# A change to a kernel

A Trainium2 kernel in raw Bass. Each change is traced through the code before it is run; then its result is given, and at the end why.

## The inputs

From the reference program:

~~~python
kernel_name = 'mk_seq_preln_d2_jaxref_r8_5db1d4'
~~~

The reference program's inputs, by name, type and shape:

~~~text
L0_attn_x: float32 [4, 512, 256]
L0_attn_Wq: float32 [256, 256]
L0_attn_bq: float32 [256]
L0_attn_Wkv: float32 [32, 256]
L0_attn_bkv: float32 [32]
L0_ffn_gate_w: float32 [2, 256]
L0_ffn_w_gate: float32 [2, 1024, 256]
L0_ffn_w_up: float32 [2, 1024, 256]
L0_ffn_w_down: float32 [2, 256, 1024]
L1_attn_W_xproj: float32 [48, 256]
L1_attn_W_dt: float32 [256, 32]
L1_attn_b_dt: float32 [256]
L1_attn_A_log: float32 [256, 8]
L1_attn_D_param: float32 [256]
L1_ffn_gate_w: float32 [64, 256]
L1_ffn_w_gate: float32 [64, 256, 176]
L1_ffn_w_up: float32 [64, 256, 176]
L1_ffn_w_down: float32 [64, 176, 256]
L1_ffn_sh_gate: float32 [352, 256]
L1_ffn_sh_up: float32 [352, 256]
L1_ffn_sh_down: float32 [256, 352]
~~~

## The kernel

This version passes the check below. Parts that the changes do not touch are left out, as marked.

~~~python
from contextlib import ExitStack
import concourse.bass as bass
from concourse import mybir
F32 = mybir.dt.float32
U32 = mybir.dt.uint32
I32 = mybir.dt.int32
ALU = mybir.AluOpType
ACT = mybir.ActivationFunctionType
AX = mybir.AxisListType.X
P = 128
B, L, D = 4, 512, 256
N = B * L
J = L // P
K = D // P
H, HD = 16, 16
QKV = D + 2 * HD
FF = 1024
HALF = FF // 512
S0 = J + 1
SLOTS = S0 * P
STEPS = S0 * HALF
NS = 8
R = D // 8
GROUP = 2
GROUPS = K * NS // GROUP
C_ON_VECTOR = (B - 2, B - 1)
E, CAP, TOPK, F1 = 64, 64, 6, 176
FC = F1 // 2
PAIRS = E // 2
RING = 8
RING_IN_BIG = 5
ROW_RING = 8
# ... lines 33 to 39 stand in the diff
LN = 3 * J + 3 + 3 * NEWTON
AT_DIFF, AT = J + 4, J + 9
RT_SEL, RT_DIFF, RT = 10, 11, 22
LOG1P = [0.999999995, -0.49999904, 0.33330004, -0.249545589, 0.196781173, -0.153118631, 0.106142647,
# ... lines 44 to 50 stand in the diff
    def __init__(self, slots):
        self.slots, self.k, self.wide = slots, 0, False
    def next(self, uses=1):
        k = self.k
        self.free_at = k - (0 if self.wide else 1)
        self.wide = uses > 1
        self.k += uses
        return k % self.slots, k
    def so_far(self):
        return self.k
def wait_from_one(eng, sem, count):
    if not isinstance(count, int) or count > 0:
        eng.wait_ge(sem, count)
def wait_apart(eng, passed, *waits):
    for sem, value in waits:
        wait_from_one(eng, sem, value)
    if any(not isinstance(v, int) for _, v in waits):
        eng.sem_inc(passed, 1)
def build(nc, x, wq_t, bq, wkv_t, bkv, gate0, wg0_t, wu0_t, wd0_t, wx_t, wdt_t, b_dt, a_log, d_par,
          gate1_t, wg1, wu1, wd1, shg_t, shu_t, shd_t, out):
    with ExitStack() as ctx:
        def sb(name, shape, dt=F32):
            return ctx.enter_context(nc.sbuf_tensor(name, shape, dt))
        def ps(name):
            return ctx.enter_context(nc.psum_tensor(name, [P, 512], F32))
        def sem(name):
            return ctx.enter_context(nc.semaphore(name))
        x_res = sb("x_res", [P, B * J, D])
        ident = sb("ident", [P, P])
        before_me = sb("before_me", [P, P])
        ones = sb("ones", [P, P])
        tok_local = sb("tok_local", [P, J])
# ... lines 83 to 89 stand in the diff
        big = sb("big", [P, 2 * K * 2 * FF + 2 * 8 * D])
        gu0 = big[:, 0:2 * K * 2 * FF].rearrange("p (e k g f) -> p e k g f", e=2, k=K, g=2)
        dn0 = big[:, 2 * K * 2 * FF:].rearrange("p (e c d) -> p e c d", e=2, c=8)
        front_sizes = dict(xn_f=J * D, front_t=K * S0 * P, xn_t=K * J * P, act_buf=4 * 512, mix=J * D, xs=S0 * D)
        front_area = sb("front_area", [P, sum(front_sizes.values())])
        in_front, start = {}, 0
        for name, size in front_sizes.items():
            in_front[name] = front_area[:, start:start + size]
# ... lines 98 to 100 left out
        for q in range(RING):
            area, n = (big, q) if q < RING_IN_BIG else (front_area, q - RING_IN_BIG)
# ... lines 103 to 132 left out
        xs = in_front["xs"].rearrange("p (s d) -> p s d", s=S0)
        sig = sb("sig", [P, 2, 512])
        xf = sb("xf", [P, J, XW])
        back_t = sb("back_t", [P, K, J, P])
        y_fm = back_t[:].rearrange("p k j t -> p k (j t)")
        x_dbl = sb("x_dbl", [R + 2 * NS, L])
        bc = sb("bc", [P, 2 * NS, L])
        sp_z = sb("sp_z", [P, K, L])
        hsh_t = sb("hsh_t", [P, 3, L])
# ... lines 142 to 148 stand in the diff
        hs = sb("hs", [P, 2, GROUP, L])
        y_half = sb("y_half", [P, L])
        sc = sb("sc", [P, J, E])
        sc66 = sb("sc66", [P, J, E + 2])
# ... lines 153 to 164 stand in the diff
            at[0] += n
            return area[:, at[0] - n:at[0]]
        ids_t = carve(E)
        xg = [carve(XW) for _ in range(ROW_RING)]
        xg_t = carve(2 * K * P).rearrange("p (s k t) -> p s k t", s=2, k=K)
# ... lines 170 to 188 stand in the diff
        w_ssm_loaded = sem("w_ssm_loaded")
        w_tail_loaded = sem("w_tail_loaded")
        pool_consts = sem("pool_consts")
        dve_consts = sem("dve_consts")
        a_ready = sem("a_ready")
        scratch_clear = sem("scratch_clear")
# ... lines 195 to 197 left out
        misc_moved = sem("misc_moved")
# ... lines 199 to 229 left out
        gate_steps = sem("gate_steps")
        gate_exp = sem("gate_exp")
        scores_copied = sem("scores_copied")
# ... lines 233 to 238 stand in the diff
        xg_loaded = [sem(f"xg_loaded{i}") for i in range(ROW_RING)]
        xg_turned = sem("xg_turned")
        xgt_ready = sem("xgt_ready")
        gu1_filled = sem("gu1_filled")
        tanh1_ready = sem("tanh1_ready")
        silu1_steps = sem("silu1_steps")
        h1_ready = sem("h1_ready")
        h1_turned = sem("h1_turned")
# ... lines 247 to 254 stand in the diff
                 ("B", "ssm_delta", 0), ("F", "ffn", 1),
                 ("B", "ssm", 0), ("A", "attn_qkv"),
                 ("F", "ffn", 2), ("B", "ssm", 1), ("B", "ssm_delta", 1), ("F", "ffn", 3), ("B", "ssm", 2),
                 ("A", "attn_score"), ("F", "ffn", 4), ("B", "ssm", 3), ("A", "attn_add"),
                 ("F", "ffn", 5), ("B", "ssm", 4), ("A", "route_gate"), ("F", "ffn", 6), ("B", "ssm", 5),
                 ("F", "ffn", 7), ("A", "route_slots"), ("B", "ssm", 6),
                 ("F", "ffn", 8), ("B", "ssm", 7), ("F", "ffn", 9),
                 ("B", "ssm_skip"), ("R", "rounds", 1), ("B", "ssm_out"), ("F", "ffn_tail"), ("B", "gates_in"),
                 ("R", "rounds", 2), ("B", "gates"), ("B", "places"), ("B", "shared", 0), ("L", "rounds", 0),
# ... lines 264 to 269 left out
        MISCS = dict(attn_qkv=J, route_slots=1, ssm_proj=1 + K, gates=1, shared_out=2)
# ... lines 271 to 274 left out
        def run(eng, stages, skips=()):
            def turn_of(batch, sides):
                for side, name, s in order:
                    if side not in sides:
                        continue
                    for ring, uses, mine in skips:
                        if name not in mine and in_stage(uses, name, s):
                            ring.next(uses[name])
                    if name in stages:
                        stages[name](batch + AHEAD[side], s)
            batches = {"A": range(B), "F": range(B), "B": range(B), "R": range(B - 1), "L": [B - 1],
                       "N": range(B)}
            for turn_no in range(-2, B):
                turn_of(turn_no, [side for side in AHEAD if turn_no + AHEAD[side] in batches[side]])
# ... lines 289 to 299 left out
        def _(sp):
            _, misc, _, _ = rings()
# ... lines 302 to 304 left out
            sp.dma_start(x_res[:, 0:J, :], xv[:, 0:J, :]).then_inc(x_loaded[0], 16)
            sp.dma_start(w_qkv[:, :, 0:D], wq_t.rearrange("(k p) n -> p k n", p=P)).then_inc(w_attn_loaded, 16)
            sp.dma_start(w_qkv[:, :, D:QKV], wkv_t.rearrange("(k p) n -> p k n", p=P)).then_inc(w_attn_loaded, 16)
            sp.dma_start(b_qkv[:, 0:D], row(bq, D)).then_inc(w_attn_loaded, 16)
            sp.dma_start(b_qkv[:, D:QKV], row(bkv, 2 * HD)).then_inc(w_attn_loaded, 16)
            sp.dma_start(g0_row[:].rearrange("p e d -> p (e d)"),
                         row(gate0.rearrange("e d -> (e d)"), 2 * D)).then_inc(w_attn_loaded, 16)
# ... lines 312 to 316 left out
            for b in range(1, B):
                sp.dma_start(x_res[:, b * J:(b + 1) * J, :], xv[:, b * J:(b + 1) * J, :]).then_inc(x_loaded[b], 16)
# ... lines 319 to 328 left out
            def ffn_load(b, _):
                wait_apart(sp, passed["sp"], (rows_sorted, (b + 1) * 16 * J))
                wait_apart(sp, passed["sp"], (x_after_ffn, b * J))
                sp.dma_start(xs, sorted_dram.rearrange("(s p) d -> p s d", p=P)).then_inc(sorted_loaded, 16)
            def ffn_out(b, _):
                wait_apart(sp, passed["sp"], (down_moved, (b + 1) * S0))
                wait_apart(sp, passed["sp"], (yt_loaded, b * 16 * J))
                sp.dma_start(ysorted_dram.rearrange("(s p) d -> p s d", p=P), xs).then_inc(ys_stored, 16)
            def ssm_proj(b, _):
                _, use = misc.next(1 + K)
                wait_apart(sp, passed["sp"], (misc_moved, use + 1))
                sp.dma_start(bc_dram, x_dbl[R:R + 2 * NS, :]).then_inc(bc_stored, 16)
                wait_apart(sp, passed["sp"], (bc_stored, (b + 1) * 16))
                wait_apart(sp, passed["sp"], (hc_ready, b * GROUPS))
                sp.dma_start(bc[:].rearrange("p n l -> p (n l)"),
                             bc_dram.rearrange("(o n) l -> o (n l)", o=1).broadcast_to([P, 2 * NS * L])
                             ).then_inc(bc_loaded, 16)
            def places(b, _):
# ... lines 347 to 357 stand in the diff
                elif isinstance(p, int) and p < RING:
                    sp.wait_ge(x_after_ffn, B * J)
                else:
                    wait_apart(sp, passed["sp"], (down1_filled, p - RING + 1))
# ... lines 362 to 364 left out
                                 ).then_inc(pair_loaded[q % RING], 16)
                sp.dma_start(dn1[q % RING], wd1.rearrange("(n e) (c p) d -> p n (e c) d", e=2, p=FC)[:, p, :, :]
                             ).then_inc(pair_loaded[q % RING], 16)
# ... lines 368 to 388 stand in the diff
            nc.gpsimd.affine_select(out=ident[:], in_=ident[:], compare_op=ALU.not_equal, fill=1.0, base=0,
                                    pattern=[[-1, P]], channel_multiplier=1).then_inc(pool_consts, 1)
            nc.gpsimd.affine_select(out=before_me[:], in_=ones[:], compare_op=ALU.is_gt, fill=0.0, base=0,
# ... lines 392 to 412 stand in the diff
                for j in range(J):
                    pool.indirect_dma_start(sorted_dram, bass.IndirectOffsetOnAxis(slot_new[:, j:j + 1], 0),
                                            xn_f[:, j, :], None).then_inc(rows_sorted, 16)
            def ffn_out(b, _):
                wait_apart(pool, passed["pool"], (slot_kept, (b + 1) * 2), (ys_stored, (b + 1) * 16))
                for j in range(J):
                    pool.indirect_dma_start(xs[:, j, :], None, ysorted_dram,
                                            bass.IndirectOffsetOnAxis(slot_idx[:, j:j + 1], 0)).then_inc(yt_loaded, 16)
            def ssm_delta(b, c):
                pool.wait_ge(z_steps, (b * K + c + 1) * ZS)
                tt(sp_z[:, c, :], delta[:, c, :], y_fm[:, c, :], ALU.mult).then_inc(du_ready, 1)
# ... lines 424 to 426 left out
            def ssm_skip(b, _):
                xn = xf[:, :, 0:D]
                tt(xn, xn, d_row[:].unsqueeze(1).broadcast_to([P, J, D]), ALU.mult).then_inc(skip_steps, 1)
                pool.wait_ge(skip_steps, b * 2 + 1)
                xb = x_res[:, bass.ds(b * J, J), :]
                tt(xb, xb, xn, ALU.add).then_inc(skip_steps, 1)
            def delta_b(b, g):
# ... lines 434 to 436 left out
                tt(hs[:, g % 2, :, :], sp_z[:, c, :].unsqueeze(1).broadcast_to([P, GROUP, L]), bc[:, n0:n0 + GROUP, :],
                   ALU.mult).then_inc(dbu_ready, 1)
            def ssm(b, g):
                if g + 1 < GROUPS:
                    delta_b(b, g + 1)
                if b not in C_ON_VECTOR:
                    pool.wait_ge(scanned, b * GROUPS + g + 1)
                    n0 = NS + g % (NS // GROUP) * GROUP
                    tt(hs[:, g % 2, :, :], hs[:, g % 2, :, :], bc[:, n0:n0 + GROUP, :], ALU.mult
                       ).then_inc(hc_ready, 1)
            def gates(b, _):
                wait_apart(pool, passed["pool"], (gate_steps, (b + 1) * GT))
                nc.gpsimd.tensor_copy(xf[:, :, D:XW], sc66[:, :, 0:E]).then_inc(scores_copied, 1)
            def fetch(p):
                pool.indirect_dma_start(xg[p % ROW_RING], None, table,
                                        bass.IndirectOffsetOnAxis(idx_get[:, p:p + 1], 0)
                                        ).then_inc(xg_loaded[p % ROW_RING], 16)
# ... lines 454 to 479 stand in the diff
            expert_of, gu_use, h_use = {}, {}, {}
            def transposes(blocks, *ready):
                slot, use = turn.next()
                wait_apart(pe, passed["pe"], (turn_moved, use - 1), *ready)
                for col, rows, width, src in blocks:
                    mm = pe.transpose(turn_ps[slot][0:width, col:col + rows], src, ident[0:rows, 0:rows])
                mm.then_inc(turn_filled, 1)
            def turn_tiles(src, tiles):
                for j0 in range(0, tiles, 2):
# ... lines 489 to 491 left out
            def attn_turn(b, _):
                if b == 0:
                    pe.wait_ge(pool_consts, 10)
                    pe.wait_ge(w_attn_loaded, 16 * 5)
                pe.wait_ge(ln_steps[0], (b + 1) * LN)
                turn_tiles(xn_f, J)
            def attn_qkv(b, _):
                for j in range(J):
                    _, use = misc.next()
                    wait_from_one(pe, misc_moved, use)
                    for k in range(K):
                        mm = pe.matmul(misc_ps[:, 0:QKV], xn_attn_t[:, k, j, :], w_qkv[:, k, :],
                                       start=(k == 0), stop=(k == K - 1))
                    mm.then_inc(misc_filled, 1)
            def route_slots(b, _):
                pe.wait_ge(route_steps, b * RT + RT_SEL)
                _, use = misc.next()
                wait_from_one(pe, misc_moved, use)
                pe.matmul(misc_ps[:, 0:J], before_me[:], rt[:, 6, 0:J], start=True, stop=True)
                pe.matmul(misc_ps[:, J:2 * J], ones[:], rt[:, 6, 0:J], start=True, stop=True).then_inc(misc_filled, 1)
            def ffn_in(b, _):
                if b == 0:
                    pe.wait_ge(w_ffn_loaded, 16 * 6)
                wait_apart(pe, passed["pe"], (route_steps, (b + 1) * RT))
# ... lines 516 to 519 left out
            def gate_up(b, s):
                j, half = s // HALF, s % HALF
                slot, use = gu.next()
                gu_use[s] = use
                wait_from_one(pe, gu_used, gu.free_at)
                for g, bank in ((0, gate_ps[slot]), (1, up_ps[slot])):
                    for k in range(K):
                        mm = pe.matmul(bank[:], xs_t[:, k, j, :],
                                       gu0[:, expert_of[j], k, g, half * 512:(half + 1) * 512],
                                       start=(k == 0), stop=(k == K - 1))
                mm.then_inc(gu_filled, 1)
# ... lines 531 to 534 left out
            def down(b, s):
                j, half = s // HALF, s % HALF
                pe.wait_ge(turn_moved, h_use[s] + 1)
                if half == 0:
                    wait_from_one(pe, down_moved, b * S0 + j)
                for c in range(4):
                    mm = pe.matmul(down_ps[:, 0:D], h0_t[:, s % 2, c * P:(c + 1) * P],
# ... lines 542 to 559 left out
            def ssm_proj(b, _):
                _, use = misc.next()
                pe.wait_ge(misc_moved, use)
                for k in range(K):
                    mm = pe.matmul(misc_ps[0:R + 2 * NS, :], w_x[:, k, :], y_fm[:, k, :],
# ... lines 565 to 580 left out
            def gates(b, _):
                _, use = misc.next()
                pe.wait_ge(misc_moved, use)
                for j in range(J):
                    for k in range(K):
                        mm = pe.matmul(misc_ps[:, j * E:(j + 1) * E], back_t[:, k, j, :], w_g1[:, k, :],
                                       start=(k == 0), stop=(k == K - 1))
                mm.then_inc(misc_filled, 1)
            def places(b, _):
                transposes([(j * P, P, E, marked[:, j, 0:E]) for j in range(J)], (top_steps, (b + 1) * TOP))
            def shared(b, m):
                rows = SH_ROWS[m]
                slot, use = gu.next(2 if m == 2 else 1)
                pe.wait_ge(gu_used, gu.free_at)
                for g, bank in ((0, gate_ps[slot]), (1, up_ps[slot])):
                    for k in range(K):
                        mm = pe.matmul(bank[0:rows, :], w_sh[:, k, g, m * P:m * P + rows], y_fm[:, k, :],
                                       start=(k == 0), stop=(k == K - 1))
                    if g == 1 or m == 2:
                        mm.then_inc(gu_filled, 1)
            def shared_out(b, _):
                pe.wait_ge(gu_used, gu.so_far())
                for j0 in range(0, J, 2):
                    _, use = misc.next()
                    pe.wait_ge(misc_moved, use)
                    for jj in range(2):
                        for m, rows in enumerate(SH_ROWS):
                            mm = pe.matmul(misc_ps[:, jj * D:(jj + 1) * D],
                                           hsh_t[0:rows, m, (j0 + jj) * P:(j0 + jj + 1) * P],
                                           w_shd[0:rows, m, :], start=(m == 0), stop=(m == 2))
                    mm.then_inc(misc_filled, 1)
            def tables(b, _):
                pe.wait_ge(ids_steps, 3)
# ... lines 614 to 618 left out
            def turn_rows(p, slot, count):
                pe.wait_ge(xg_loaded[slot], 16 * count)
                wait_from_one(pe, xgt_ready, p)
                for k in range(K):
                    mm = pe.transpose(turn_ps[0][:, k * P:(k + 1) * P], xg[slot][:, k * P:(k + 1) * P], ident[:])
                mm.then_inc(xg_turned, 1)
            def gate_up1(p, q, i):
                pe.wait_ge(pair_loaded[q % RING], 48 * (i * (ROW_RING // RING) + q // RING + 1))
                pe.wait_ge(xgt_ready, p + 1)
                wait_from_one(pe, h1_ready, p - 1)
                for k in range(K):
                    for e in range(2):
                        mm = pe.matmul(gate_ps[q % 2][e * CAP:(e + 1) * CAP, 0:FSH],
                                       xg_t[:, q % 2, k, e * CAP:(e + 1) * CAP], gu1[q % RING][:, e * K + k, :],
                                       start=(k == 0), stop=(k == K - 1))
                mm.then_inc(gu1_filled, 1)
            def turn_h1(p, par):
                pe.wait_ge(h1_ready, p + 1)
                wait_from_one(pe, h1t_ready, p)
                for c in range(2):
                    mm = pe.transpose(turn_ps[1][0:FC, c * P:(c + 1) * P], h1[:, par, c * FC:(c + 1) * FC], ident[:])
                mm.then_inc(h1_turned, 1)
            def down1(p, slot):
                par = slot % 2
                pe.wait_ge(h1t_ready, p + 1)
                wait_from_one(pe, yo_halves, 2 * (p - 1))
                for c in range(2):
                    for e in range(2):
                        mm = pe.matmul(y_ps[par][e * CAP:(e + 1) * CAP, 0:D],
                                       h1_t[:, par, c, e * CAP:(e + 1) * CAP], dn1[slot % RING][:, e * 2 + c, :],
                                       start=(c == 0), stop=(c == 1))
                mm.then_inc(down1_filled, 1)
            def pair(p, q, i):
                gate_up1(p, q, i)
                if not isinstance(p, int) or p + 1 < PAIRS:
                    turn_rows(p + 1, (q + 1) % ROW_RING, i + 1 if q + 1 < ROW_RING else i + 2)
                if not isinstance(p, int) or p >= 1:
                    turn_h1(p - 1, (q - 1) % 2)
                if not isinstance(p, int) or p >= 2:
                    down1(p - 2, (q - 2) % ROW_RING)
            turn_rows(0, 0, 1)
            run_pairs(pe, pair)
# ... lines 661 to 666 stand in the diff
            turn, misc, gu, _ = rings()
            def move_turned(out_ap, of_bank):
                slot, use = turn.next()
                act.wait_ge(turn_filled, use + 1)
                nc.scalar.copy(out_ap, of_bank(turn_ps[slot])).then_inc(turn_moved, 1)
            def move_tiles(dst, tiles):
                for j0 in range(0, tiles, 2):
                    w = min(2, tiles - j0)
                    move_turned(dst[:, :, j0:j0 + w, :],
# ... lines 676 to 686 left out
            def half_tanh(rows, uses):
                slot, use = gu.next(uses)
# ... lines 689 to 694 left out
            def move_y(b, j):
                act.wait_ge(down_filled, b * S0 + j + 1)
                nc.scalar.copy(xs[:, j, :], down_ps[:, 0:D]).then_inc(down_moved, 1)
# ... lines 698 to 711 left out
            def ssm_proj(b, _):
# ... lines 713 to 715 left out
                nc.scalar.copy(x_dbl[:], misc_ps[0:R + 2 * NS, :]).then_inc(misc_moved, 1)
            def ssm_exp(b, _):
                act.wait_ge(z_ready, (b + 1) * K)
                nc.scalar.activation(sp_e, sp_z[:], ACT.Abs).then_inc(sp_funcs, 1)
                act.wait_ge(sp_funcs, b * 2 + 1)
                nc.scalar.activation(sp_e, sp_e, ACT.Exp, scale=-1.0).then_inc(sp_funcs, 1)
            def ssm(b, g):
# ... lines 723 to 727 left out
                    act.wait_ge(dve_consts, 1)
                wait_from_one(act, scanned, b * GROUPS + max(g - 1, 0))
                for n in range(GROUP):
# ... lines 731 to 737 stand in the diff
                move_tiles(back_t, J)
            def gates(b, _):
                _, use = misc.next()
                act.wait_ge(misc_moved, use + 1)
                nc.scalar.activation(sc[:], sc[:], ACT.Exp).then_inc(gate_exp, 1)
            def places(b, _):
# ... lines 744 to 763 left out
            def pair(p, q, i):
                act.wait_ge(gu1_filled, p + 1)
                wait_from_one(act, h1_ready, p - 1)
                nc.scalar.activation(sig1[:, q % 2, :], gate_ps[q % 2][:, 0:F1], ACT.Tanh, scale=0.5
                                     ).then_inc(tanh1_ready, 1)
                if not isinstance(p, int) or p + 1 < PAIRS:
                    move_rows(p + 1, (q + 1) % 2)
                if not isinstance(p, int) or p >= 1:
                    move_h1(p - 1, (q - 1) % 2)
# ... lines 773 to 778 stand in the diff
            tt, ts, stt = nc.vector.tensor_tensor, nc.vector.tensor_scalar, nc.vector.scalar_tensor_tensor
            reduce, recip = nc.vector.tensor_reduce, nc.vector.reciprocal
            def wide(ap, n):
                return ap.unsqueeze(2).broadcast_to([P, ap.shape[1], n])
            def norm(n, b, dst):
                s, w, mv = ln_steps[n], ln_w[n], ln_mv[n]
                for j in range(J):
                    nc.vector.bn_stats(ln_st[n][:, j, :], x_res[:, b * J + j, :]).then_inc(s, 1)
                wait_apart(dve, passed["dve"], (s, b * LN + J))
# ... lines 788 to 790 left out
                ts(w[:, 0, :], mv[:, :, 1], EPS, None, ALU.add).then_inc(s, 1)
                dve.wait_ge(s, b * LN + 2 * J + 1)
                v, t, r = (w[:, row, :] for row in range(3))
                ts(t.bitcast(I32), v.bitcast(I32), 1, None, ALU.logical_shift_right).then_inc(s, 1)
                dve.wait_ge(s, b * LN + 2 * J + 2)
                ts(r.bitcast(I32), t.bitcast(I32), -1.0, float(HALF_EXPONENT), ALU.mult, ALU.add).then_inc(s, 1)
                for step in range(NEWTON):
                    dve.wait_ge(s, b * LN + 2 * J + 3 + 3 * step)
                    tt(t, r, r, ALU.mult).then_inc(s, 1)
                    dve.wait_ge(s, b * LN + 2 * J + 4 + 3 * step)
                    stt(out=t, in0=t, scalar=-0.5, in1=v, op0=ALU.mult, op1=ALU.mult).then_inc(s, 1)
                    dve.wait_ge(s, b * LN + 2 * J + 5 + 3 * step)
                    stt(out=r, in0=t, scalar=1.5, in1=r, op0=ALU.add, op1=ALU.mult).then_inc(s, 1)
                dve.wait_ge(s, b * LN + 2 * J + 3 + 3 * NEWTON)
                for j in range(J):
                    ts(dst[:, j, 0:D], x_res[:, b * J + j, :], mv[:, j, 0:1], r[:, j:j + 1],
                       ALU.subtract, ALU.mult).then_inc(s, 1)
            def attn_in(b, _):
                if b == 0:
                    dve.wait_ge(x_loaded[0], 16)
                    dve.wait_ge(pool_consts, 10)
                elif b == 1:
                    for loaded in x_loaded[1:]:
                        dve.wait_ge(loaded, 16)
                wait_from_one(dve, rows_sorted, b * 16 * J)
                norm(0, b, xn_f)
# ... lines 817 to 823 stand in the diff
                    tt(q_buf[:, j, :], misc_ps[:, 0:D], b_qkv[:, 0:D], ALU.add).then_inc(attn_steps, 1)
                    tt(kv[:, j, :], misc_ps[:, D:QKV], b_qkv[:, D:QKV], ALU.add).then_inc(misc_moved, 1)
                dve.wait_ge(misc_moved, use + 1)
            w4 = mix.rearrange("p j (h d) -> p j h d", h=H)
            score, best, diff, ex, den, rec, prob = (att_s[:, r, :] for r in range(7))
            def attn_score(b, _):
# ... lines 830 to 832 left out
                tt(w4, q4, k4, ALU.mult).then_inc(attn_steps, 1)
                dve.wait_ge(attn_steps, b * AT + J + 1)
                reduce(score, mix.rearrange("p j (h d) -> p (j h) d", h=H), AX, ALU.add).then_inc(attn_steps, 1)
                dve.wait_ge(attn_steps, b * AT + J + 2)
                reduce(best, score.unsqueeze(2), AX, ALU.max).then_inc(attn_steps, 1)
                dve.wait_ge(attn_steps, b * AT + J + 3)
                tt(diff, score, best, ALU.subtract).then_inc(attn_steps, 1)
            def attn_add(b, _):
                v4 = kv[:, :, HD:2 * HD].unsqueeze(2).broadcast_to([P, J, H, HD])
                dve.wait_ge(attn_exp, b + 1)
                reduce(den, ex.unsqueeze(2), AX, ALU.add).then_inc(attn_steps, 1)
# ... lines 844 to 846 left out
                tt(prob, ex, rec, ALU.mult).then_inc(attn_steps, 1)
                dve.wait_ge(attn_steps, b * AT + J + 7)
                tt(w4, v4, prob.rearrange("p (j h) -> p j h", j=J).unsqueeze(3).broadcast_to([P, J, H, HD]),
                   ALU.mult).then_inc(attn_steps, 1)
                dve.wait_ge(attn_steps, b * AT + J + 8)
                xb = x_res[:, bass.ds(b * J, J), :]
                tt(xb, xb, mix, ALU.add).then_inc(attn_steps, 1)
                wait_apart(dve, passed["dve"], (attn_steps, (b + 1) * AT))
            def route_gate(b, _):
# ... lines 856 to 867 left out
                tt(rt[:, 6, 0:J], lg[:, :, 1], lg[:, :, 0], ALU.is_gt).then_inc(s, 1)
                dve.wait_ge(s, b * RT + 9)
                tt(rt[:, 2, :].rearrange("p (j e) -> p j e", e=2), lg, wide(best, 2), ALU.subtract).then_inc(s, 1)
            def route_slots(b, _):
# ... lines 872 to 874 left out
                reduce(rt[:, 4, 0:J], ex, AX, ALU.add).then_inc(s, 1)
# ... lines 876 to 879 left out
                tt(rt[:, 5, J:2 * J], rt[:, 4, J:2 * J], rt[:, 5, 0:J], ALU.mult).then_inc(s, 1)
                _, use = misc.next()
                dve.wait_ge(misc_filled, use + 1)
                nc.vector.tensor_copy(rt[:, 7, :], misc_ps[:, 0:2 * J]).then_inc(misc_moved, 1)
                dve.wait_ge(misc_moved, use + 1)
                nc.vector.tensor_tensor_scan(rt[:, 8, 0:J], ones[:, 0:J], rt[:, 7, J:2 * J], 0.0,
                                             ALU.mult, ALU.add).then_inc(s, 1)
                tt(rt[:, 9, 0:J], rt[:, 7, 0:J], rt[:, 7, J:2 * J], ALU.subtract).then_inc(s, 1)
# ... lines 888 to 895 left out
            def silu(rows, dst, uses):
                slot, use = gu.next(uses)
# ... lines 898 to 914 left out
            def ffn_out(b, _):
# ... lines 916 to 925 left out
            def ssm_proj(b, _):
# ... lines 927 to 936 left out
            def ssm_delta(b, c):
# ... lines 938 to 945 left out
                stt(out=d, in0=sp_z[:, c, :], scalar=0.0, in1=d, op0=ALU.max, op1=ALU.add).then_inc(s, 1)
            def ssm(b, g):
                flat = "p n l -> p (n l)"
# ... lines 949 to 951 left out
                nc.vector.tensor_tensor_scan(buf.rearrange(flat), d_a[:, g % 2, :, :].rearrange(flat),
                                             buf.rearrange(flat), 0.0, ALU.mult, ALU.add).then_inc(scanned, 1)
                if b in C_ON_VECTOR:
                    n0 = NS + g % (NS // GROUP) * GROUP
                    dve.wait_ge(scanned, b * GROUPS + g + 1)
                    tt(buf, buf, bc[:, n0:n0 + GROUP, :], ALU.mult).then_inc(hc_ready, 1)
# ... lines 958 to 960 left out
            def add_up(b, g):
                c, quarter = g // (NS // GROUP), g % (NS // GROUP)
                dve.wait_ge(hc_ready, b * GROUPS + g + 1)
                if quarter == 0:
                    tt(y_fm[:, c, :], hs[:, g % 2, 0, :], hs[:, g % 2, 1, :], ALU.add).then_inc(group_summed, 1)
                else:
                    dve.wait_ge(group_summed, b * GROUPS + g)
                    tt(y_half[:], hs[:, g % 2, 0, :], hs[:, g % 2, 1, :], ALU.add).then_inc(sum_steps, 1)
                    dve.wait_ge(sum_steps, b * (GROUPS - K) + g - c)
                    tt(y_fm[:, c, :], y_fm[:, c, :], y_half[:], ALU.add).then_inc(group_summed, 1)
# ... lines 971 to 973 left out
            def ssm_out(b, _):
# ... lines 975 to 977 left out
                xb = x_res[:, bass.ds(b * J, J), :]
                tt(xb, xb, y_tok, ALU.add).then_inc(x_after_ssm, 1)
                wait_apart(dve, passed["dve"], (x_after_ssm, b + 1))
            def gates_in(b, _):
                norm(3, b, xf)
            def gates(b, _):
# ... lines 984 to 989 left out
                tt(sc[:], lg, wide(sc_s[:, 0, :], E), ALU.subtract).then_inc(misc_moved, 1)
                dve.wait_ge(gate_exp, b + 1)
                reduce(sc_s[:, 1, :], sc[:], AX, ALU.add).then_inc(s, 1)
# ... lines 993 to 996 left out
                tt(sc66[:, :, 0:E], sc[:], wide(sc_s[:, 2, :], E), ALU.mult).then_inc(s, 1)
                wait_apart(dve, passed["dve"], (s, (b + 1) * GT))
            def places(b, _):
# ... lines 1000 to 1004 left out
                dve.wait_ge(s, b * TOP + J)
                nc.vector.memset(top[:, :, TOPK:TOPK + 1], -1.0).then_inc(s, 1)
                nc.vector.memset(top[:, :, TOPK + 1:TOPK + 2], -2.0).then_inc(s, 1)
                wait_apart(dve, passed["dve"], (s, b * TOP + J + 2))
                for j in range(J):
# ... lines 1010 to 1017 stand in the diff
                if m == 0:
                    dve.wait_ge(turn_moved, values_turned[b])
                first, last = m * ROUNDS // 3, (m + 1) * ROUNDS // 3
                for r in range(first, last):
                    nc.vector.max(keep[:, 8 * r:8 * r + 8], work[:]).then_inc(s, 1)
                    dve.wait_ge(s, b * RD + 2 * r + 1)
                    nc.vector.match_replace(out=work[:], in_to_replace=keep[:, 8 * r:8 * r + 8], in_values=work[:],
                                            imm_value=0.0).then_inc(s, 1)
                    dve.wait_ge(s, b * RD + 2 * r + 2)
                if last == ROUNDS:
                    nc.vector.tensor_copy(work[:, 0:CAP], keep[:]).then_inc(s, 1)
                    dve.wait_ge(s, (b + 1) * RD)
            def shared(b, m):
                silu(SH_ROWS[m], hsh_t[0:SH_ROWS[m], m, :], 2 if m == 2 else 1)
            def shared_out(b, _):
# ... lines 1033 to 1073 stand in the diff
                s = sig1[:, par, :]
                dve.wait_ge(tanh1_ready, p + 1)
                stt(out=s, in0=s, scalar=1.0, in1=gate_ps[par][:, 0:F1], op0=ALU.add, op1=ALU.mult
                    ).then_inc(silu1_steps, 1)
                dve.wait_ge(silu1_steps, p + 1)
# ... lines 1079 to 1088 stand in the diff
    from concourse.bass_utils import run_bass_kernel_spmd
    def arr(name, *axes):
        a = np.asarray(inputs[name])
        return np.ascontiguousarray(a.transpose(axes) if axes else a)
    arrays = {
        "x": arr("L0_attn_x").reshape(N, D),
# ... lines 1095 to 1100 left out
        "b_dt": np.ascontiguousarray(arr("L1_attn_b_dt").reshape(K, P).T), "a_log": arr("L1_attn_A_log"), "d_par": arr("L1_attn_D_param"),
        "gate1_t": arr("L1_ffn_gate_w", 1, 0),
        "wg1": arr("L1_ffn_w_gate"), "wu1": arr("L1_ffn_w_up"), "wd1": arr("L1_ffn_w_down"),
        "shg_t": arr("L1_ffn_sh_gate", 1, 0), "shu_t": arr("L1_ffn_sh_up", 1, 0),
        "shd_t": arr("L1_ffn_sh_down", 1, 0),
    }
# ... lines 1107 to 1113 stand in the diff
~~~

## The check

Each version is built for the chip and then run in the instruction-level simulator with its race detector on. The run must end, and the outputs must be finite and agree with the reference within bounds. A version can fail by a data race, a semaphore race, a deadlock, NaN or inf, wrong values, a read of memory that it has not written, or a refusal by the build. The simulator fills memory that was never written with NaN and refuses most reads of bytes that still belong to an earlier tile.

## Change 1, to the kernel above

~~~diff
--- before.py
+++ after.py
@@ -33,7 +33,12 @@
 FSH = 2 * F1
 SH_ROWS = [128, 128, FSH - 256]
 XW = D + E
-ROWS = N + CAP
+EMPTY = E * CAP
+PER_TOKEN = 8
+TABLE_ROWS = N + EMPTY // PER_TOKEN
+PART_ROWS = PER_TOKEN * N + EMPTY
+YO_RING = 4
+TILES = B * J
 EPS = 1e-5
 HALF_EXPONENT = 0x5F3759DF
 NEWTON = 3
@@ -44,7 +49,7 @@
          -0.0570642008, 0.019907161, -0.00325637848]
 ZS = len(LOG1P) + 1
 GT = 4
-TOP = 2 * J + 3
+TOP = 2 * J + 6
 ROUNDS = CAP // 8
 RD = 2 * ROUNDS + 1
 class Ring:
@@ -83,7 +88,8 @@
         last_slot = sb("last_slot", [P, J])
         tok_value = sb("tok_value", [P, B * J])
         tile_thr = sb("tile_thr", [1, S0])
-        place_no = sb("place_no", [CAP, CAP])
+        slot_no = sb("slot_no", [E, CAP])
+        zeros = sb("zeros", [P, XW])
         w_qkv = sb("w_qkv", [P, K, QKV])
         b_qkv = sb("b_qkv", [P, QKV])
         g0_row = sb("g0_row", [P, 2, D])
@@ -142,7 +148,6 @@
         sp_e = hsh_t[:, 0:K, :]
         io_buf = sb("io_buf", [P, J * D])
         y_tok = io_buf[:].rearrange("p (j d) -> p j d", j=J)
-        o_sb = y_tok
         q_buf = y_tok
         delta = sb("delta", [P, K, L])
         d_a = sb("d_a", [P, 2, GROUP, L])
@@ -153,12 +158,14 @@
         sc_s = sb("sc_s", [P, 3, J])
         top = sb("top", [P, J, 8])
         marked = sb("marked", [P, J, E + 2])
+        chosen = sc
+        nth = y_half[:, 0:J * E].rearrange("p (j e) -> p j e", j=J)
         work = sb("work", [CAP, CAP + L])
         keep = sb("keep", [CAP, CAP])
         ids = sb("ids", [CAP, 2, CAP])
         ids_z = sb("ids_z", [CAP, CAP])
         idx_get = sb("idx_get", [P, PAIRS], U32)
-        idx_add = sb("idx_add", [CAP, E], U32)
+        idx_put = sb("idx_put", [P, PAIRS], U32)
         area = bc[:].rearrange("p n l -> p (n l)")
         at = [0]
         def carve(n):
@@ -170,19 +177,24 @@
         sig1 = carve(2 * F1).rearrange("p (s f) -> p s f", s=2)
         h1 = carve(2 * F1).rearrange("p (s f) -> p s f", s=2)
         h1_t = carve(4 * P)[0:FC, :].rearrange("p (s c t) -> p s c t", s=2, c=2)
-        yo = carve(2 * D).rearrange("p (s d) -> p s d", s=2)
-        clear = carve(XW)
+        yo = carve(YO_RING * D).rearrange("p (s d) -> p s d", s=YO_RING)
+        part_size = TOPK * D
+        parts = [mem[:, n * part_size:(n + 1) * part_size] for mem, count in ((big, 8), (front_area, 5), (area, 3))
+                 for n in range(count)]
         gate_ps = [ps("gate_ps0"), ps("gate_ps1")]
         up_ps = [ps("up_ps0"), ps("up_ps1")]
         turn_ps = [ps("turn_ps0"), ps("turn_ps1")]
         down_ps = ps("down_ps")
         misc_ps = ps("misc_ps")
         y_ps = [down_ps, misc_ps]
+        banks = (*gate_ps, *up_ps, *turn_ps, down_ps, misc_ps)
+        sum_ps = [banks[i % len(banks)][:, 0:D] for i in range(TILES)]
         sorted_dram = nc.dram_tensor("sorted_dram", (SLOTS, D), F32).ap()
         ysorted_dram = nc.dram_tensor("ysorted_dram", (SLOTS, D), F32).ap()
         bc_dram = nc.dram_tensor("bc_dram", (2 * NS, L), F32).ap()
-        table = nc.dram_tensor("table", (ROWS, XW), F32).ap()
-        odd_out = nc.dram_tensor("odd_out", (ROWS, D), F32).ap()
+        table = nc.dram_tensor("table", (TABLE_ROWS, XW), F32).ap()
+        part_rows = nc.dram_tensor("part_rows", (PART_ROWS, D), F32).ap()
+        part_of = part_rows[0:PER_TOKEN * N, :].rearrange("(i p r) d -> i p (r d)", p=P, r=PER_TOKEN)[:, :, D:D + part_size]
         x_loaded = [sem(f"x_loaded{b}") for b in range(B)]
         w_attn_loaded = sem("w_attn_loaded")
         w_ffn_loaded = sem("w_ffn_loaded")
@@ -233,6 +245,7 @@
         top_steps = sem("top_steps")
         round_steps = sem("round_steps")
         table_stored = sem("table_stored")
+        parts_clear = sem("parts_clear")
         out_stored = sem("out_stored")
         ids_steps = sem("ids_steps")
         pair_loaded = [sem(f"pair_loaded{i}") for i in range(RING)]
@@ -247,8 +260,10 @@
         h1t_ready = sem("h1t_ready")
         down1_filled = sem("down1_filled")
         yo_halves = sem("yo_halves")
-        rows_added = [sem("even_rows_added"), sem("odd_rows_added")]
-        sums_added = sem("sums_added")
+        rows_put = [sem(f"rows_put{i}") for i in range(YO_RING)]
+        part_loaded = [sem(f"part_loaded{i}") for i in range(TILES)]
+        parts_summed = sem("parts_summed")
+        out_ready = sem("out_ready")
         passed = {e: sem(f"passed_{e}") for e in ("sp", "pool", "pe", "dve")}
         order = [("F", "ffn_in"), ("B", "ssm_in"), ("R", "rounds", 0), ("A", "attn_in"), ("B", "ssm_proj"),
                  ("B", "ssm_exp"), ("F", "ffn", 0), ("A", "attn_turn"), ("L", "weights_ahead"),
@@ -347,11 +362,10 @@
                 wait_apart(sp, passed["sp"], (scores_copied, b + 1))
                 sp.dma_start(table[0:N, :].rearrange("(b j p) d -> p b j d", b=B, p=P)[:, b, :, :],
                              xf[:]).then_inc(table_stored, 16)
-            def shared_out(b, _):
-                _, use = misc.next(2)
-                wait_apart(sp, passed["sp"], (misc_moved, use + 2))
-                sp.dma_start(out[0:N, :].rearrange("(b j p) d -> p b j d", b=B, p=P)[:, b, :, :],
-                             o_sb).then_inc(out_stored, 16)
+            def ssm_exp(b, _):
+                for j in range(J):
+                    sp.dma_start(part_of[b * J + j].rearrange("p (r d) -> p r d", r=TOPK),
+                                 zeros[:, 0:D].unsqueeze(1).broadcast_to([P, TOPK, D])).then_inc(parts_clear, 16)
             def weights(p, q, i):
                 if isinstance(p, int) and p < RING_IN_BIG:
                     sp.wait_ge(down_filled, B * S0)
@@ -368,21 +382,22 @@
             def weights_ahead(b, _):
                 for q in range(RING):
                     weights(q, q, 0)
-            sp.wait_ge(scratch_clear, 64)
-            run(sp, dict(ffn_load=ffn_load, ffn_out=ffn_out, ssm_proj=ssm_proj, places=places, shared_out=shared_out,
+            sp.wait_ge(pool_consts, 10)
+            run(sp, dict(ffn_load=ffn_load, ffn_out=ffn_out, ssm_proj=ssm_proj, ssm_exp=ssm_exp, places=places,
                          weights_ahead=weights_ahead),
-                [(misc, MISCS, ("ssm_proj", "shared_out"))])
+                [(misc, MISCS, ("ssm_proj",))])
             with sp.Fori(1, PAIRS // RING) as i:
                 for q in range(RING):
                     weights(i * RING + q, q, i)
-            sp.wait_ge(out_stored, 16 * B)
-            for added in rows_added:
-                sp.wait_ge(added, 16 * PAIRS)
-            sp.wait_ge(sums_added, 16)
+            for put in rows_put:
+                sp.wait_ge(put, 16 * PAIRS // YO_RING)
+            for i in range(TILES):
+                sp.dma_start(parts[i], part_of[i]).then_inc(part_loaded[i], 16)
+            sp.wait_ge(out_stored, 16 * TILES)
         @block.gpsimd
         def _(pool):
             tt = nc.gpsimd.tensor_tensor
-            nc.gpsimd.memset(clear, 0.0).then_inc(pool_consts, 1)
+            nc.gpsimd.memset(zeros[:], 0.0).then_inc(pool_consts, 1)
             nc.gpsimd.memset(ones[:], 1.0).then_inc(pool_consts, 1)
             nc.gpsimd.memset(ident[:], 0.0).then_inc(pool_consts, 1)
             pool.wait_ge(pool_consts, 3)
@@ -392,21 +407,18 @@
                                     pattern=[[1, P]], channel_multiplier=-1).then_inc(pool_consts, 1)
             for dst, pattern, base, mult in ((tok_local[:], [[P, J]], 0, 1),
                                              (last_slot[:], [[-P, J]], SLOTS - 1, -1),
-                                             (tok_value[:], [[-P, B * J]], N, -1),
+                                             (tok_value[:], [[-PER_TOKEN * L, B], [TOPK - PER_TOKEN * P, J]],
+                                              PER_TOKEN * N, -PER_TOKEN),
                                              (tile_thr[:], [[-P, S0]], L, 0),
-                                             (place_no[:], [[1, CAP]], 0, 0)):
+                                             (slot_no[:], [[1, CAP]], 0, CAP)):
                 nc.gpsimd.iota(dst, pattern, base=base, channel_multiplier=mult,
                                allow_small_or_imprecise_dtypes=True).then_inc(pool_consts, 1)
             pool.dma_start(sorted_dram.rearrange("(s p) d -> p s d", p=P),
-                           clear[:, 0:D].unsqueeze(1).broadcast_to([P, S0, D])).then_inc(scratch_clear, 16)
-            pool.dma_start(table[N:ROWS, :], clear[0:CAP, :]).then_inc(scratch_clear, 16)
-            pool.dma_start(out[N:ROWS, :], clear[0:CAP, 0:D]).then_inc(scratch_clear, 16)
-            pool.wait_ge(x_loaded[0], 16)
-            pool.wait_ge(w_attn_loaded, 16 * 5)
-            pool.dma_start(odd_out.rearrange("(a p) d -> p a d", p=CAP),
-                           clear[0:CAP, 0:D].unsqueeze(1).broadcast_to([CAP, ROWS // CAP, D])
+                           zeros[:, 0:D].unsqueeze(1).broadcast_to([P, S0, D])).then_inc(scratch_clear, 16)
+            empty_rows = table[N:TABLE_ROWS, :].rearrange("(a p) d -> p a d", p=P)
+            pool.dma_start(empty_rows, zeros[:].unsqueeze(1).broadcast_to(empty_rows.shape)
                            ).then_inc(scratch_clear, 16)
-            pool.wait_ge(scratch_clear, 64)
+            pool.wait_ge(scratch_clear, 32)
             def route_slots(b, _):
                 wait_apart(pool, passed["pool"], (ln_steps[1], (b + 1) * LN), (route_steps, (b + 1) * RT),
                            (sorted_loaded, b * 16))
@@ -454,26 +466,17 @@
             def tables(b, _):
                 pool.wait_ge(ids_steps, 6)
                 pool.wait_ge(table_stored, 16 * B)
+                pool.wait_ge(parts_clear, 16 * TILES)
                 for p in range(ROW_RING):
                     fetch(p)
             run(pool, dict(route_slots=route_slots, ffn_out=ffn_out, ssm_delta=ssm_delta, ssm=ssm, ssm_skip=ssm_skip, gates=gates,
                            tables=tables))
-            pool.wait_ge(out_stored, 16 * B)
             for p in range(PAIRS):
                 pool.wait_ge(yo_halves, 2 * (p + 1))
-                for e in range(2):
-                    wait_from_one(pool, rows_added[e], 16 * p)
-                    pool.indirect_dma_start((out, odd_out)[e],
-                                            bass.IndirectOffsetOnAxis(idx_add[:, 2 * p + e:2 * p + e + 1], 0),
-                                            yo[e * CAP:(e + 1) * CAP, p % 2, :], None, compute_op=ALU.add
-                                            ).then_inc(rows_added[e], 16)
+                pool.indirect_dma_start(part_rows, bass.IndirectOffsetOnAxis(idx_put[:, p:p + 1], 0),
+                                        yo[:, p % YO_RING, :], None).then_inc(rows_put[p % YO_RING], 16)
                 if p + ROW_RING < PAIRS:
                     fetch(p + ROW_RING)
-            pool.wait_ge(rows_added[0], 16 * PAIRS)
-            pool.wait_ge(rows_added[1], 16 * PAIRS)
-            pool.dma_start(out[0:N, :].rearrange("(p r) d -> p (r d)", p=P),
-                           odd_out[0:N, :].rearrange("(p r) d -> p (r d)", p=P), accum_op=ALU.add, max_dma_last_dim=8192
-                           ).then_inc(sums_added, 16)
         @block.tensor
         def _(pe):
             turn, misc, gu, _ = rings()
@@ -661,6 +664,14 @@
             turn_h1(PAIRS - 1, (PAIRS - 1) % 2)
             down1(PAIRS - 2, (PAIRS - 2) % ROW_RING)
             down1(PAIRS - 1, (PAIRS - 1) % ROW_RING)
+            for i in range(TILES):
+                pe.wait_ge(part_loaded[i], 16)
+                if i >= len(banks):
+                    pe.wait_ge(out_ready, i - len(banks) + 1)
+                for k in range(TOPK):
+                    mm = pe.matmul(sum_ps[i], ident[:], parts[i][:, k * D:(k + 1) * D],
+                                   start=(k == 0), stop=(k == TOPK - 1))
+                mm.then_inc(parts_summed, 1)
         @block.scalar
         def _(act):
             act.preload_act_table_set("exp_and_others")
@@ -731,7 +742,6 @@
                     nc.scalar.activation(d_a[:, g % 2, n, 1:L], delta[:, c, 1:L], ACT.Exp,
                                          scale=a_col[:, c, n0 + n:n0 + n + 1]).then_inc(da_ready, 1)
             def ssm_out(b, _):
-                wait_from_one(act, out_stored, b * 16)
                 for j0 in range(0, J, 2):
                     move_turned(y_tok[:, j0:j0 + 2, :], lambda bank: bank[:].rearrange("p (j d) -> p j d", j=2))
             def gates_in(b, _):
@@ -773,6 +783,9 @@
             move_rows(0, 0)
             run_pairs(act, pair)
             move_h1(PAIRS - 1, (PAIRS - 1) % 2)
+            for i in range(TILES):
+                act.wait_ge(out_ready, i + 1)
+                act.dma_start(out[i * P:(i + 1) * P, :], x_res[:, i, :]).then_inc(out_stored, 16)
         @block.vector
         def _(dve):
             turn, misc, gu, silu_ring = rings()
@@ -817,7 +830,6 @@
             def attn_qkv(b, _):
                 if b == 0:
                     dve.wait_ge(w_attn_loaded, 16 * 5)
-                wait_from_one(dve, out_stored, (b - 2) * 16)
                 for j in range(J):
                     _, use = misc.next()
                     dve.wait_ge(misc_filled, use + 1)
@@ -1010,8 +1022,16 @@
                     nc.vector.match_replace(out=marked[:, j, :], in_to_replace=top[:, j, :], in_values=sc66[:, j, :],
                                             imm_value=-3.0).then_inc(s, 1)
                 dve.wait_ge(s, b * TOP + 2 * J + 2)
-                stt(out=marked[:, :, 0:E], in0=marked[:, :, 0:E], scalar=-3.0,
-                    in1=wide(tok_value[:, bass.ds(b * J, J)], E), op0=ALU.is_equal, op1=ALU.mult).then_inc(s, 1)
+                ts(chosen[:], marked[:, :, 0:E], -3.0, None, ALU.is_equal).then_inc(s, 1)
+                dve.wait_ge(s, b * TOP + 2 * J + 3)
+                flat = chosen[:].rearrange("p j e -> p (j e)")
+                nc.vector.tensor_tensor_scan(nth.rearrange("p j e -> p (j e)"), flat, flat, 0.0, ALU.add, ALU.max
+                                             ).then_inc(s, 1)
+                dve.wait_ge(s, b * TOP + 2 * J + 4)
+                stt(out=nth, in0=nth, scalar=-1.0, in1=wide(tok_value[:, bass.ds(b * J, J)], E),
+                    op0=ALU.mult, op1=ALU.add).then_inc(s, 1)
+                dve.wait_ge(s, b * TOP + 2 * J + 5)
+                tt(marked[:, :, 0:E], nth, chosen[:], ALU.mult).then_inc(s, 1)
             values_turned = {}
             def rounds(b, m):
                 s = round_steps
@@ -1033,41 +1053,41 @@
                 for j0 in range(0, J, 2):
                     _, use = misc.next()
                     dve.wait_ge(misc_filled, use + 1)
-                    tt(o_sb[:, j0:j0 + 2, :], x_res[:, bass.ds(b * J + j0, 2), :],
-                       misc_ps[:].rearrange("p (j d) -> p j d", j=2), ALU.add).then_inc(misc_moved, 1)
+                    xb = x_res[:, bass.ds(b * J + j0, 2), :]
+                    tt(xb, xb, misc_ps[:].rearrange("p (j d) -> p j d", j=2), ALU.add).then_inc(misc_moved, 1)
             nc.vector.memset(d_a[:], 0.0).then_inc(dve_consts, 1)
             nc.vector.memset(work[:], 0.0).then_inc(dve_consts, 1)
             nc.vector.memset(sc66[:, :, E:E + 1], -1.0).then_inc(dve_consts, 1)
             nc.vector.memset(sc66[:, :, E + 1:E + 2], -2.0).then_inc(dve_consts, 1)
             def tables(b, _):
-                stt(out=ids_z[:], in0=keep[:], scalar=0.0, in1=place_no[:], op0=ALU.is_equal, op1=ALU.mult
+                stt(out=ids_z[:], in0=keep[:], scalar=0.0, in1=slot_no[:], op0=ALU.is_equal, op1=ALU.mult
                     ).then_inc(ids_steps, 1)
                 dve.wait_ge(ids_steps, 1)
                 for half in range(2):
-                    stt(out=ids[:, half, :], in0=ids_z[:], scalar=float(N), in1=keep[:], op0=ALU.add, op1=ALU.subtract
+                    stt(out=ids[:, half, :], in0=ids_z[:], scalar=float(PER_TOKEN * N), in1=keep[:], op0=ALU.add, op1=ALU.subtract
                         ).then_inc(ids_steps, 1)
                 turn.next()
                 dve.wait_ge(turn_moved, turn.so_far())
                 by_pair = ids_t.rearrange("p (n e) -> p n e", e=2)
                 for e in range(2):
                     rows = slice(e * CAP, (e + 1) * CAP)
-                    nc.vector.tensor_copy(idx_get[rows, :], by_pair[rows, :, e]).then_inc(ids_steps, 1)
-                nc.vector.tensor_copy(idx_add[:], ids_t[0:CAP, :]).then_inc(ids_steps, 1)
+                    nc.vector.tensor_copy(idx_put[rows, :], by_pair[rows, :, e]).then_inc(ids_steps, 1)
+                dve.wait_ge(ids_steps, 5)
+                ts(idx_get[:], idx_put[:], 3, None, ALU.logical_shift_right).then_inc(ids_steps, 1)
             run(dve, dict(attn_in=attn_in, attn_qkv=attn_qkv, attn_score=attn_score, attn_add=attn_add,
                           route_gate=route_gate, route_slots=route_slots, ffn_in=ffn_in, ffn=ffn, ffn_out=ffn_out,
                           ssm_norm=ssm_norm, ssm_proj=ssm_proj, ssm_delta=ssm_delta, ssm=ssm, ssm_skip=ssm_skip,
                           ssm_out=ssm_out, gates_in=gates_in, gates=gates, places=places, shared=shared,
                           shared_out=shared_out, rounds=rounds, tables=tables),
                 [(turn, TURNS, ("ssm_out", "tables"))])
-            def weigh(p, slot):
-                par = slot % 2
+            def weigh(p, slot, before):
+                par, at_yo = slot % 2, slot % YO_RING
                 dve.wait_ge(down1_filled, p + 1)
-                for added in rows_added:
-                    wait_from_one(dve, added, 16 * (p - 1))
+                wait_from_one(dve, rows_put[at_yo], 16 * before)
                 for e in range(2):
                     rows = slice(e * CAP, (e + 1) * CAP)
                     col = D + e + 2 * p
-                    ts(yo[rows, par, :], y_ps[par][rows, 0:D], xg[slot][rows, bass.ds(col, 1)], None,
+                    ts(yo[rows, at_yo, :], y_ps[par][rows, 0:D], xg[slot][rows, bass.ds(col, 1)], None,
                        ALU.mult).then_inc(yo_halves, 1)
             def pair(p, q, i):
                 par = q % 2
@@ -1079,10 +1099,14 @@
                 stt(out=h1[:, par, :], in0=s, scalar=0.5, in1=gate_ps[par][:, F1:FSH], op0=ALU.mult, op1=ALU.mult
                     ).then_inc(h1_ready, 1)
                 if not isinstance(p, int) or p >= 2:
-                    weigh(p - 2, (q - 2) % ROW_RING)
+                    slot = (q - 2) % ROW_RING
+                    weigh(p - 2, slot, (i if q >= 2 else i - 1) * (ROW_RING // YO_RING) + slot // YO_RING)
             run_pairs(dve, pair)
-            weigh(PAIRS - 2, (PAIRS - 2) % ROW_RING)
-            weigh(PAIRS - 1, (PAIRS - 1) % ROW_RING)
+            for p in (PAIRS - 2, PAIRS - 1):
+                weigh(p, p % ROW_RING, p // YO_RING)
+            for i in range(TILES):
+                dve.wait_ge(parts_summed, i + 1)
+                tt(x_res[:, i, :], x_res[:, i, :], sum_ps[i], ALU.add).then_inc(out_ready, 1)
 def kernel(**inputs):
     import numpy as np
     import concourse.bacc as bacc
@@ -1107,7 +1131,7 @@
     nc = bacc.Bacc("TRN2", target_bir_lowering=False, num_devices=1)
     args = [nc.dram_tensor(f"in_{n}", a.shape, mybir.dt.from_np(a.dtype), kind="ExternalInput").ap()
             for n, a in arrays.items()]
-    args.append(nc.dram_tensor("out_rows", (ROWS, D), F32, kind="ExternalOutput").ap())
+    args.append(nc.dram_tensor("out_rows", (N, D), F32, kind="ExternalOutput").ap())
     build(nc, *args)
     r = run_bass_kernel_spmd(nc, [{f"in_{n}": a for n, a in arrays.items()}], core_ids=[0])
-    return r.results[0]["out_rows"][0:N].reshape(B, L, D)
+    return r.results[0]["out_rows"].reshape(B, L, D)
~~~

### Trace

1. The diff in order, no judgement yet.
   - Constants: `EMPTY`=4096, `TABLE_ROWS`=2048+512=2560, `PART_ROWS`=16384+4096=20480, `YO_RING`=4, `TILES`=16, `TOP`=2J+6=14.
   - Buffers: `slot_no` replaces `place_no`, `zeros` replaces carved `clear`, and `idx_put` replaces `idx_add`. `chosen` aliases `sc`, `nth` aliases `y_half`, `o_sb` goes, `yo` has four slots, and `parts` aliases `big`, `front_area` and `area`.
   - PSUM and DRAM: `sum_ps` covers all eight banks; `part_rows` replaces `odd_out`.
   - Semaphores: `parts_clear`, `rows_put`, `part_loaded`, `parts_summed` and `out_ready` replace `rows_added` and `sums_added`.
   - SP clears and later loads part rows. Pool scatters plainly. PE sums, DVE adds into `x_res`, and ACT stores.
   - `places`, `tables`, `shared_out` and `weigh` change; two `out_stored` waits go; the output has N rows.

2. Do the aliases fit? `big` holds 8192+4096=12288 floats, exactly 8·1536. `front_area` holds 1024+1280+1024+2048+1024+1280=7680, exactly 5·1536. `area` is 16·512=8192; three parts use 4608. The carve is 64+2560+512+704+704+512+1024=6080, inside 8192. SBUF grows by 1280 bytes for `zeros` and shrinks by 128 for the index tile. Some allocations are left out, so the total cannot be formed.

3. Is the id arithmetic right? `tok_value` = 16384 − 4096b − 1018j − 8p. `match_replace` marks six real scores per tile, since top entries 6 and 7 are −1 and −2 and match the two pad columns. The scan computes max(state+c, c), a running count across j, so tile j gives 6j+1 to 6j+6. Then `nth*-1 + tok_value` gives 16384 − 8t − k with t=512b+128j+p and k from 1 to 6. First token: 16383 to 16378. Middle, t=640: 16384−5120−k. Last, t=2047: 7 down to 2. All are positive and distinct, so zero still means empty and the earliest tokens are still kept first.

4. Do the ids address the right rows? `tables` makes (0+16384)−keep = 8t+k. An empty slot gives 16384+64e+c, at most 20479, since `slot_no` has channel multiplier `CAP`. Shifting right by 3 gives t, or 2048 to 2559 for empties, all within `TABLE_ROWS`. `part_of[i]` takes columns 256 to 1791 of a token's eight rows, which are rows 1 to 6. No row number repeats, so the Trainium skill's warning about duplicate scatter indices in its DMA page does not bite. All values are exact in fp32; the shift on U32 is a raw-bit operation.

5. Are all rows initialised? `empty_rows` clears four blocks of 128, rows 2048 to 2559. SP's `ssm_exp` clears rows 1 to 6 for each of 16 tiles, so `parts_clear` reaches 256. Pool waits for 256 in `tables`, before every scatter. The wait is for the full total, so mixed partial completions cannot pass it. `zeros` is complete before SP reads it: 3 memsets, 2 selects and 5 iotas make the 10 in `pool_consts`.

6. What of SP's removed wait `scratch_clear, 64`? Pool now waits for 32, matching its two DMAs. SP reads `sorted_dram` only after `rows_sorted`, which Pool increments after that wait. The former Pool waits on `x_loaded[0]` and `w_attn_loaded` guarded no operand of the printed clears.

7. Do the step counts in `places` agree? J+2+J=10, then increments to 11, 12, 13 and 14; each consumer waits for 11, 12 and 13. PE waits `(b+1)*14`. `chosen` overwrites `sc` after `gate_steps` reached `(b+1)*GT`. `nth` overwrites `y_half`, whose last read led through `group_summed`, the output transposes and `ssm_out`. The next batch writes `y_half` only after `rounds` 0 has waited for `turn_moved`, downstream of the last `nth` read. The alias is ordered.

8. Could removing `out_stored` expose `io_buf`? Its DMA reader `o_sb` is gone. `q_buf` is rewritten after DVE waits `x_after_ssm`; ACT writes `y_tok` after `turn_filled`, which follows PE work fed by later DVE increments. SP's skip list now advances `misc` by two for `shared_out`, keeping use numbers.

9. `shared_out` writes `x_res` in place. The reads in `norm(3)` precede PE's gate work and the `misc_filled` that DVE waited on, so no reader remains. DVE's late add comes after `parts_summed`, whose chain includes all pair work.

10. Pair loop, `weigh`: p'=0 to 3 has before=0, no wait. p'=4 waits `rows_put[0]` ≥16. With i=1,q=0, p'=6, slot 6, slot index 2, before=(0)·2+1=1=6//4. With i=2,q=5, p'=19, slot 3, before=4=19//4. The last, p=31, waits 16·7=112. The next put into a slot needs the halves written behind that wait, so one slot's semaphore never has two scatters in flight. Pool needs only `yo_halves` ≥2(p+1) and PE needs 2(p−1), so no cycle appears.

11. `ids_steps`: 1, 3, 5 after two copies into `idx_put`, wait 5, then 6 for `idx_get`. Pool waits 6, covering both index tiles. The scatter takes 128 rows of 256 floats with one index per partition.

12. Final phase: SP waits 128 on each of four `rows_put`, eight scatters each. Every `down1`, and so every reader of weights, `xg_t` and `h1`, is finished before parts land, and so is every scatter, the reader of `yo`. Each tile has its own `part_loaded`. PE at i=8 waits `out_ready` ≥1, which frees bank 0; at i=15 it waits 8, which frees bank 7. Earlier bank readers lie behind `yo_halves` or `h1t_ready`. Each accumulation group starts with k=0 and closes before its bank is reused. ACT stores after `out_ready` ≥i+1, and SP ends on 256. The 16 stores cover all 2048 output rows.

13. Is any operand unlawful? The identity matmul reads SBUF and writes 256 fp32 columns in one bank. DVE adds with one PSUM input. The DMAs are HWDGE copies without cast, or indirect ones on Pool. The two-dimensional iota pattern covers 16 elements for a flat 16-column tile; the Trainium skill does not say whether the shapes must match, and nothing printed makes it a refusal. Semaphores grow by 20; the full count is not printed.

14. Weighing: no printed line yields a fault. The riskiest new access is the load of `parts` over live weight and row buffers, closed by `sp.wait_ge(put, 16 * PAIRS // YO_RING)` on all four slots. Remaining doubt lies in the unseen SBUF total and the iota form. The forecast is a pass.

Verdict before the run: it passes the check (chance of passing: 83 in 100).

### Result

The version passed the check. It also gave the right result on a Trainium2 chip.

## Why change 1 passed

A near version failed with a data race:

~~~text
PsumBankConflict: PSUM bank conflict (core 0): DVE READ(gate_ps0) and the earlier PE WRITE(gate_ps0) both use PSUM bank 0, partitions 0-31, and nothing orders them: the earlier instruction is PE instruction #1245 and engine DVE is only synchronized with PE instructions through #1239.
Prior Instruction I-4734 :  PE Matmult out=[dt.float32@gate_ps0_set+256:[[512, 128], [1, 256]]] in=[dt.float32@big_set+2816:[[12288, 128], [1, 256]], dt.float32@ident_set:[[128, 128], [1, 128]]] start_tensor_calc=False stop_tensor_calc=True tile_size=(128, 128) tile_position=(0, 0)  update:S[parts_summed]++1
[cut]
~~~

From that version to this one:

~~~diff
--- before.py
+++ after.py
@@ -188,6 +188,6 @@
         misc_ps = ps("misc_ps")
         y_ps = [down_ps, misc_ps]
-        sum_ps = [bank[:, half * D:(half + 1) * D]
-                  for bank in (*gate_ps, *up_ps, *turn_ps, down_ps, misc_ps) for half in range(2)]
+        banks = (*gate_ps, *up_ps, *turn_ps, down_ps, misc_ps)
+        sum_ps = [banks[i % len(banks)][:, 0:D] for i in range(TILES)]
         sorted_dram = nc.dram_tensor("sorted_dram", (SLOTS, D), F32).ap()
         ysorted_dram = nc.dram_tensor("ysorted_dram", (SLOTS, D), F32).ap()
@@ -667,4 +667,6 @@
             for i in range(TILES):
                 pe.wait_ge(part_loaded[i], 16)
+                if i >= len(banks):
+                    pe.wait_ge(out_ready, i - len(banks) + 1)
                 for k in range(TOPK):
                     mm = pe.matmul(sum_ps[i], ident[:], parts[i][:, k * D:(k + 1) * D],
~~~

The place most easily broken is the final sum, where PE fills PSUM for one tile while DVE reads an earlier one. The near version put two tiles in each bank. Tile 0 was columns 0 to 255 of `gate_ps0`, and tile 1 was the half at `gate_ps0_set+256`.

DVE read tile 0 after `dve.wait_ge(parts_summed, i + 1)`, which synchronised it with PE only through #1239. Tile 1's six matmuls end at #1245, the instruction named in the message. Disjoint columns do not help: the message reports a conflict per bank and partitions, and the Trainium skill's PSUM page states the same rule by bank and quadrant.

Here `banks[i % len(banks)][:, 0:D]` gives tiles 0 to 7 eight different banks. Tile i shares a bank only with tile i+8, and `pe.wait_ge(out_ready, i - len(banks) + 1)` closes that reuse. Tile 8 waits for 1, so tile 0 has been read; tile 15 waits for 8, so tile 7 has been read. DVE increments `out_ready` on the adding instruction itself.

For the same two engines on one bank, the PSUM page reports a hardware error and wrong data when the accesses coincide. The near version on a chip is not run. The passing version was right on a chip.

The trace in hindsight. The forecast was right. Step 12 decided it: it traced the waits at i=8 and i=15 and the banks they free, though step 14 ranked the `parts` load as the riskiest access.

Step 1 is false in "two `out_stored` waits go": three go outright, on Pool, in ACT's `ssm_out` and in DVE's `attn_qkv`, and SP's changes from `16 * B` to `16 * TILES`. Step 2 is false in "704+704" and "6080": `carve(2 * F1)` is 352, so the sum is 64+2560+512+352+352+512+1024 = 5376, still inside 8192.

Steps 2 and 13 left open the SBUF total, the semaphore count and the two-dimensional iota pattern; the result settles that the build accepts all three. Step 8 leaned partly on left-out lines. Step 13 is false in "or indirect ones on Pool": Pool also issues the plain clears of `sorted_dram` and `empty_rows` with `pool.dma_start`.

To carry over. When a change lets PE fill PSUM tiles while DVE drains earlier ones, map each tile to its bank rather than to its columns, and check that PE waits for the read of the last tile in that bank before writing there again.
